# A change to a kernel

A Trainium2 kernel in raw Bass. Each change is traced through the code before it is run; then its result is given, and at the end why.

## The inputs

The reference program's inputs, by name, type and shape:

~~~text
L0_attn_x: float32 [8, 256, 128]
L0_attn_Wq: float32 [128, 128]
L0_attn_bq: float32 [128]
L0_attn_Wk: float32 [128, 128]
L0_attn_bk: float32 [128]
L0_attn_Wv: float32 [128, 128]
L0_attn_bv: float32 [128]
L0_attn_Wo: float32 [128, 128]
L0_attn_bo: float32 [128]
L0_ffn_wg: float32 [64, 128]
L0_ffn_shared_w1: float32 [768, 128]
L0_ffn_shared_w2: float32 [128, 384]
L0_ffn_expert_w1: float32 [64, 768, 128]
L0_ffn_expert_w2: float32 [64, 128, 384]
L1_attn_Wq: float32 [4, 128, 128]
L1_attn_bq: float32 [4, 128]
L1_attn_Wk: float32 [4, 128, 128]
L1_attn_bk: float32 [4, 128]
L1_attn_Wv: float32 [4, 128, 128]
L1_attn_bv: float32 [4, 128]
L1_attn_Wo: float32 [4, 128, 128]
L1_attn_bo: float32 [4, 128]
L1_attn_W1: float32 [4, 128, 512]
L1_attn_b1: float32 [4, 512]
L1_attn_W2: float32 [4, 512, 128]
L1_attn_b2: float32 [4, 128]
L1_attn_ln1_s: float32 [4, 128]
L1_attn_ln1_b: float32 [4, 128]
L1_attn_ln2_s: float32 [4, 128]
L1_attn_ln2_b: float32 [4, 128]
L1_attn_lnf_s: float32 [128]
L1_attn_lnf_b: float32 [128]
L1_ffn_w_router: float32 [128]
L1_ffn_w_block: float32 [128, 128]
~~~

## The kernel

This version passes the check below. Parts that the changes do not touch are left out, as marked.

~~~python
from contextlib import ExitStack
import numpy as np
import concourse.bass as bass
from concourse import mybir
ALU = mybir.AluOpType
ACT = mybir.ActivationFunctionType
AX = mybir.AxisListType
F32 = mybir.dt.float32
F16 = mybir.dt.float16
I32 = mybir.dt.int32
U32 = mybir.dt.uint32
P = 128
D = 128
# ... lines 14 to 16 left out
GT = 4
GROUP = GT * P
GROUPS = TOK // GROUP
HEADS, DH = 16, 8
NE, TOPK, CAP, FFN = 64, 8, 160, 384
FB = FFN // P
# ... lines 23 to 33 left out
C_HEAD = 0
C_SEL = C_HEAD + HEADS
C_ID = C_SEL + 32 * DH
# ... lines 37 to 45 left out
def constants():
# ... lines 47 to 49 left out
    same_head = (r[:, None] // DH) == (r[None, :] // DH)
    c[:, C_BLK:C_BLK + P] = same_head
    c[:, C_HEAD:C_HEAD + HEADS] = (r[:, None] // DH) == np.arange(HEADS)[None, :]
    for e in range(DH):
# ... lines 54 to 60 left out
    half = D // 2
    freq = np.exp(np.arange(half, dtype=np.float32) * np.float32(-np.log(10000.0) / (half - 1))).astype(np.float32)
# ... lines 63 to 73 left out
        self.eng, self.sem, self.n, self.off = eng, sem, 0, 0
# ... lines 75 to 79 left out
        self.eng.wait_ge(self.sem, number)
    def loop(self, i, per):
        self.n0, self.per = self.n, per
        self.off = i * per
    def end_loop(self, times):
        assert self.n - self.n0 == self.per, (self.n - self.n0, self.per)
        self.n = self.n0 + times * self.per
        self.off = 0
def program(nc, cst, xt0, xr0, l0w, l0p, l0r, bo0, l0s, ew, l1w, l1p, l1r, fin_r, mod_w, out):
    with ExitStack() as ctx:
        def sb(name, shape, dt=F32):
            return ctx.enter_context(nc.sbuf_tensor(name, [P] + shape, dt))
        sems = {}
        def sem(name):
            if name not in sems:
                sems[name] = ctx.enter_context(nc.semaphore(name))
            return sems[name]
        bank = [ctx.enter_context(nc.psum_tensor(f"bank{i}", [P, 512], F32)) for i in range(8)]
        dispatch_dram = nc.dram_tensor("dispatch_rows", [TOK, ROUTED], F32).ap()
        returned_dram = nc.dram_tensor("returned_rows", [TOK * TOPK, D], F32).ap()
        C = sb("consts", [C_ALL])
        ident = C[:, C_ID:C_ID + P]
        tri16, ones16 = sb("tri16", [P], F16), sb("ones16", [P], F16)
        x1 = sb("x1", [TILES, D])
        x1t = sb("x1t", [TOK])
        shared = sb("shared", [TILES, D])
        logits = sb("logits", [TILES, NE])
        gates = sb("gates", [TILES, NE])
        ring = sb("ring", [RING, 9 * D])
        arena = sb("arena", [ARENA])
        def carve(parts, at=0):
            made = {}
            for name, shape, dt in parts:
                n = int(np.prod(shape))
                words = n if dt != F16 else n // 2
                a = arena[:, at:at + words]
                if dt != F32:
                    a = a.bitcast(dt)
                if len(shape) == 2:
                    a = a.rearrange("p (a b) -> p a b", b=shape[1])
                elif len(shape) == 3:
                    a = a.rearrange("p (a b c) -> p a b c", b=shape[1], c=shape[2])
                made[name] = a
# ... lines 123 to 131 stand in the diff
        kv_bias = sb("kv_bias", [2 * D])
        bo_bc = sb("bo_bc", [D])
        sw = sb("sw", [NE + 9 * D])
        small = sb("small", [1024])
        den = small[:, 0:2 * 64].rearrange("p (u n) -> p u n", u=2)
        rden = small[:, 128:128 + 2 * 64].rearrange("p (u n) -> p u n", u=2)
        low_bits = small[:, 256:512].bitcast(I32)
        replaced = small[:, 768:1024].rearrange("p (i e) -> p i e", e=NE)
        NORMS = {"first": (0, 0), "combine": (0, GROUPS), "final": (0, 2 * GROUPS),
                 "norm1": (1, 0), "second": (1, GROUPS * LAYERS), "norm2": (2, 0), "last": (2, GROUPS * LAYERS)}
        SHIFTS = {"first": ("shift_first_then_combine", 0), "combine": ("shift_first_then_combine", GROUPS - 1),
                  "norm1": ("shift_norm1_then_second", -1), "second": ("shift_norm1_then_second", GROUPS - 1),
                  "norm2": ("shift_late_norm2", 2 - GROUPS * LAYERS), "last": ("shift_last", 0),
                  "final": ("shift_final", 0)}
        stats = sb("stats", [6, GT, 6])
        mv = sb("mv", [6, GT, 2])
        veps = sb("veps", [6, GT])
        rstd = sb("rstd", [6, GT])
        neg_mean, shift = sb("neg_mean", [6, GT]), sb("shift", [6, GT])
        minus_half = sb("minus_half", [GT])
        minus_one = sb("minus_one", [1])
        zeros = sb("zeros", [1024])
        hidden = sb("hidden", [3 * FB, GROUP])
        place16 = sb("place16", [TILES * NE], F16)
        new_token = sb("new_token", [GT * NE], F16)
        a_code, b_code = sb("a_code", [RA * EG], F16), sb("b_code", [RB * NE], F16)
        token16 = hidden[:, 3 * FB - 1].bitcast(F16)
        carry = sb("carry", [2, NE], F16)
        index_parts = sb("index_parts", [2, 4, RB])
        route = small[:, 512:768]
        best8 = sb("best8", [TILES, 8])
        slots = sb("slots", [NEG, 2, RB])
        picked = sb("picked", [4, 2 * RB, EG])
        gather_all, scatter_all = sb("gather_all", [NEG, RB], U32), sb("scatter_all", [NEG, RB], U32)
        slot_gate = sb("slot_gate", [NEG, RB])
        picked_gate = sb("picked_gate", [RB, EG])
        TE = TILES * NE
        R = carve([("a", (NEG, TILES, RA * EG), F16), ("b", (2 * RB, TE), F16), ("mask", (TE,), F16)])
        at_mask = (RA * TE + 2 * RB * TE) // 2
        ai16, bi16 = zeros[:, 0:TE // 2].bitcast(F16), zeros[:, TE // 2:TE].bitcast(F16)
        Z = 2 * D + 1
        LW, LP = 12 * P, 9
        at_relu = ARENA - (2 * FFB * GROUP + 2 * TOPK * D)
        B = carve([("h", (GROUPS, GT, D), F32), ("ht", (GROUPS, GROUP), F32), ("q", (GROUPS, GROUP), F32),
                   ("z", (GROUPS, GT * Z), F32), ("kp", (GROUPS, GT, D), F32), ("eq", (2, GROUP), F32),
                   ("ek", (2, GT, D), F32), ("kvm", (GROUPS, 2 * (D + HEADS)), F32)])
        B.update(carve([("relu", (2, FFB, GROUP), F32)], at_relu))
# ... lines 179 to 190 left out
        flat_hidden = hidden[:].rearrange("p a n -> p (a n)")
        at = 0
        for name, shape in (("xt", (2, EG, RB * RA)), ("yt", (2, RB, P)), ("silu", (2, FB * CAP)), ("prod", (2, FB * CAP))):
            n = int(np.prod(shape))
# ... lines 195 to 198 left out
        assert at <= 3 * FB * GROUP
# ... lines 200 to 204 left out
        def cols(buf, g):
            return buf[:, bass.ds(g * GROUP, GROUP)]
        def bank3(b, n=P):
            return bank[b][:, 0:GT * n].rearrange("p (i n) -> p i n", n=n)
        def norm_stats(v, ch, kind, n, g, src, shifted=False):
# ... lines 210 to 217 left out
            if shifted or kind in ("first", "second", "last"):
                v.tensor_scalar(neg_mean[:, s, :], mv[:, s, :, 0], -1.0, None, ALU.mult)
# ... lines 220 to 227 left out
        def norm_shift(pool, kind, n, g):
# ... lines 229 to 231 left out
            pool.tensor_tensor(shift[:, s, :], neg_mean[:, s, :], rstd[:, s, :], ALU.mult).then_inc(
# ... lines 233 to 240 left out
        def norm_apply(v, kind, n, g, src, dst, done):
# ... lines 242 to 244 left out
            for i in range(GT):
                ins = v.tensor_scalar(dst[:, i, :], src[:, i, :], mv[:, s, i, 0:1], rstd[:, s, i:i + 1],
                                      ALU.subtract, ALU.mult)
# ... lines 248 to 260 left out
        scores = flat_ring[:, at:at + 2 * GROUP].rearrange("p (s n) -> p s n", s=2)
        at += 2 * GROUP
        at_spare = at
        spare = [hidden[:].rearrange("p a n -> p (a n)")[:, TOPK * D * k:TOPK * D * (k + 1)] for k in range(4)]
# ... lines 265 to 289 left out
                for j in range(GROUPS):
                    slot(l * GROUPS + (j - 1), GROUPS - 1 + j, l)
            if body:
                body(None)
            slot(ITEMS - 1, ITEMS - 1, 1)
            tail()
        def item(k, back):
            return 0 <= k - back < ITEMS
        def layer_of(l, k, back):
            return l + ((k - back) // GROUPS - 1)
        def layer_col(l, k):
            return layer_cols[:, bass.ds(l, 1), k:k + 1].rearrange("p a n -> p (a n)")
        def zrow(g):
            return B["z"][:, g].rearrange("p (i n) -> p i n", n=Z)
        def kvm(g):
            return B["kvm"][:, g].rearrange("p (b n) -> p b n", b=2)
        logits_i = logits[:].rearrange("p i e -> p (i e)").bitcast(I32)
        xt, w0 = A["xt"], A["w"]
        W_Q, W_K, W_O = 0, P, 3 * P
        head = C[:, C_HEAD:C_HEAD + HEADS]
        E_ORDER = (0, 2, 4, 6, 1, 3, 5, 7)
        CUMS = 1 + DH
        BY_V = 2
        TAKEN = 3.0e38
        minus_top, top_sum, inv_sum = route[:, 0:16], route[:, 16:32], route[:, 32:48]
        best_exp = route[:, 64:192].rearrange("p (i k) -> p i k", k=TOPK)
        taken = route[:, 192:256]
        def hidden_banks(m):
            return ((0, 2), (5, 6), (3, 4), (5, 6), (0, 2), (3, 4))[m]
        FOUND = ((0,), (1,), (2, 3), (4, 5), (6, 7))
        def call_of(Q):
            return [Q // 2 in qs for qs in FOUND].index(True)
        def slot_bank(call):
            return bank[(1, 6)[call % 2]]
        def group_of(buf, g):
            return buf[:, GT * NE * g:GT * NE * g + GT * NE]
        def key_value_parts(g, odd, t):
            out = A["kvp"][:, g % 2, t, :].rearrange("p (e o h d) -> p o e h d", o=2, h=HEADS, d=DH)[:, odd]
            kp = A["kp"][:, g % 2, t, :].rearrange("p (h d) -> p h d", d=DH)
            val = A["z"][:, g % 2, t, D:2 * D].rearrange("p (e o h) -> p o e h", o=2, h=HEADS)[:, odd]
            return (out, kp.unsqueeze(1).to_broadcast([P, DH // 2, HEADS, DH]),
                    val.unsqueeze(3).to_broadcast([P, DH // 2, HEADS, DH]))
        def products_done(g, odd):
# ... lines 333 to 339 stand in the diff
            sp.dma_start(cols(xt, 0), cols(xt0, 0)).then_inc(sem("first_in"), 16)
            sp.dma_start(l0ps[:], l0p).then_inc(sem("l0p_then_mod_in"), 16)
            sp.dma_start(kv_bias[:], l0r.partition_broadcast(P)).then_inc(sem("l0p_then_mod_in"), 16)
            sp.dma_start(C[:, 0:C_BLK], cst[:, 0:C_BLK]).then_inc(sem("first_consts_in"), 16)
            sp.dma_start(cols(xt, 1), cols(xt0, 1)).then_inc(sem("second_xt_then_qkv_in"), 16)
            sp.dma_start(w0[:, W_O:], l0w[:, W_O:]).then_inc(sem("wo_then_o_in"), 16)
            sp.dma_start(xr[:], xr0).then_inc(sem("xr_then_fin_in"), 16)
            sp.dma_start(xt[:, 2 * GROUP:], xt0[:, 2 * GROUP:]).then_inc(sem("xt_then_up_in"), 16)
            sp.dma_start(sw[:], l0s).then_inc(sem("sw_then_down_in"), 16)
            sp.dma_start(C[:, C_BLK:], cst[:, C_BLK:]).then_inc(sem("consts_in"), 16)
            for j in range(RING):
                sp.dma_start(ring[:, j, :], ew[j]).then_inc(sem(f"expert_then_tile_in{j}"), 16)
            sp.wait_ge(sem("zeros_ready"), 1)
            zrows = returned_dram.rearrange("(n p r) d -> n p (r d)", p=P, r=8)
            for n in range(TOK * TOPK // (8 * P)):
                sp.dma_start(zrows[n], zeros[:]).then_inc(sem("zeroed"), 16)
            rows = dispatch_dram.rearrange("(i p) c -> p i c", p=P)
            for g in range(GROUPS):
                sp.wait_ge(sem("x1_ready"), g + 1)
                sp.dma_start(rows[:, GT * g:GT * g + GT, 0:D], tiles(x1, g)).then_inc(sem("rows_out"), 16)
                if g:
                    sp.wait_ge(sem("gates_ready"), g)
                    sp.dma_start(rows[:, GT * (g - 1):GT * g, D:ROUTED], tiles(gates, g - 1)).then_inc(sem("rows_out"), 16)
            sp.wait_ge(sem("gates_ready"), GROUPS)
            sp.dma_start(rows[:, GT * (GROUPS - 1):, D:ROUTED], tiles(gates, GROUPS - 1)).then_inc(sem("rows_out"), 16)
            for n in range(RING, NE):
                sp.wait_ge(sem("expert_mm"), n - RING + LAG + 1)
                sp.dma_start(ring[:, n % RING, :], ew[n]).then_inc(sem(f"expert_then_tile_in{n % RING}"), 16)
            sp.wait_ge(sem("rows_mm"), NE + LAG - 1)
            sp.dma_start(w_qkv, l1w[0][:, 0:3 * P]).then_inc(sem("second_xt_then_qkv_in"), 16)
            sp.dma_start(layer_cols[:], l1p).then_inc(sem("cols_in"), 16)
            sp.dma_start(lrows, l1r.rearrange("l a d -> l (a d)").partition_broadcast(P)).then_inc(sem("rows_in"), 16)
            sp.dma_start(w_o, l1w[0][:, 3 * P:4 * P]).then_inc(sem("wo_then_o_in"), 16)
            mine = returned_dram.rearrange("(i p k) d -> i p (k d)", p=P, k=TOPK)
            for u in range(BACK):
                sp.wait_ge(sem(f"scattered{u}"), 16 * RB * len(range(u, NEG, BACK)))
            for i in range(TILES):
                sp.dma_start(spare[i], mine[i]).then_inc(returned_in(i)[0], 16)
            sp.dma_start(w_up, l1w[0][:, 4 * P:8 * P]).then_inc(sem("xt_then_up_in"), 16)
            sp.dma_start(w_down, l1w[0][:, 8 * P:12 * P]).then_inc(sem("sw_then_down_in"), 16)
            sp.dma_start(mod_sb, mod_w).then_inc(sem("l0p_then_mod_in"), 16)
            sp.dma_start(fin_rows, fin_r.rearrange("a d -> (a d)").partition_broadcast(P)).then_inc(sem("xr_then_fin_in"), 16)
            with sp.Fori(1, LAYERS) as l:
# ... lines 383 to 396 left out
        def _(pe):
            cum, ones = C[:, C_CUM:C_CUM + P], C[:, C_ONES:C_ONES + P]
            tile_of = lambda t: slice(P * t, P * t + P)
            def project_first(g):
# ... lines 401 to 411 left out
                for h in range(2):
# ... lines 413 to 417 left out
                        pe.wait_ge(sem("x1t_ready"), g - 2)
                    for t in range(2):
                        mm = pe.matmul(bank[1 + h][:, 2 * D * t:2 * D * t + 2 * D],
                                       xt[:, GROUP * g + P * (2 * h + t):GROUP * g + P * (2 * h + t) + P],
                                       w0[:, W_K:W_K + 2 * D], start=True, stop=True)
                    mm.then_inc(sem("kv_mm"), 1)
            def sum_keys(g):
                pe.wait_ge(sem("kp0_ready"), g + 1)
                if g:
                    pe.wait_ge(sem("cum_read"), CUMS * g - 2)
                to = bank[3 + CUMS * g % 3]
                for t in range(GT):
                    if t % 2:
                        pe.matmul(to[:, tile_of(t)], A["kp"][:, g % 2, t - 1, :], ones, start=True, stop=False)
                    mm = pe.matmul(to[:, tile_of(t)], A["kp"][:, g % 2, t, :], cum, start=(t % 2 == 0), stop=True)
                mm.then_inc(sem("cum_mm"), 1)
            def sum_products(g, k):
                c = CUMS * g + 1 + k
                e = E_ORDER[k]
                pe.wait_ge(sem("kvp_ready"), products_done(g, e % 2))
                if g == 0:
                    pe.wait_ge(sem("kvp_v_ready"), BY_V)
                if c >= 3:
                    pe.wait_ge(sem("cum_read"), c - 2)
                for t in range(GT):
                    mm = pe.matmul(bank[3 + c % 3][:, tile_of(t)], A["kvp"][:, g % 2, t, P * e:P * e + P], cum,
                                   start=True, stop=True)
                mm.then_inc(sem("cum_mm"), 1)
            def first_state(g):
                if g + 1 < GROUPS:
                    pe.wait_ge(sem("z0_ready"), 2 * (g + 1) + 1)
                else:
                    pe.wait_ge(sem("inv_den_ready"), g)
                for b in range(2):
                    mm = pe.matmul(bank[1][:, P * b:P * b + P], A["kp"][:, g % 2, 2 * b, :],
                                   A["z"][:, g % 2, 2 * b, D:2 * D], start=True, stop=True)
                mm.then_inc(sem("state0_mm"), 1)
            def denominators(g):
                pe.wait_ge(sem("cum_read"), CUMS * g + 1)
                if g + 1 < GROUPS:
                    pe.wait_ge(sem("q_parts"), g + 2)
                else:
# ... lines 460 to 476 stand in the diff
                for b in range(2):
                    pe.matmul(bank[6][:, tile_of(2 * b + 1)], A["kvm"][:, b, :], A["q"][:, g % 2, tile_of(2 * b + 1)],
                              start=False, stop=False)
            def turn_denominators(g):
                pe.wait_ge(sem("wide_ready"), g + 1)
                pe.wait_ge(sem("kvm0_ready"), g + 1)
                for t in range(GT):
                    mm = pe.transpose(bank[1][:, tile_of(t)], A["wide"][:, t, :], ident)
                mm.then_inc(sem("turned_den"), 1)
            def attention_out(g, to):
                if g == 0:
                    pe.wait_ge(sem("wo_then_o_in"), 16)
                pe.wait_ge(sem("an_ready"), g + 1)
                if to == 7 and g >= 2:
                    pe.wait_ge(sem("rank_read"), g - 1)
                if to == 1:
                    pe.wait_ge(sem("inv_den_ready"), g + 1)
                for t in range(GT):
                    mm = pe.matmul(bank[to][:, tile_of(t)], A["ant"][:, tile_of(t)], w0[:, W_O:W_O + P],
                                   start=True, stop=True)
                mm.then_inc(sem("wo_mm"), 1)
            def turn_x1(g):
                pe.wait_ge(sem("x1_ready"), g + 1)
                if g + 2 < GROUPS:
                    pe.wait_ge(sem("z0_ready"), 2 * (g + 2) + 2)
                elif g + 1 < GROUPS:
                    pe.wait_ge(sem("x1t_ready"), g)
                else:
                    pe.wait_ge(sem("hidden_ready"), 1)
                for t in range(GT):
                    mm = pe.transpose(bank[2][:, tile_of(t)], x1[:, GT * g + t, :], ident)
                mm.then_inc(sem("turned_x1"), 1)
            def route_logits(g):
                if g == 0:
                    pe.wait_ge(sem("sw_then_down_in"), 16)
                pe.wait_ge(sem("x1t_ready"), g + 1)
                if g + 1 < GROUPS:
                    pe.wait_ge(sem("rden_ready"), g + 2)
                else:
                    pe.wait_ge(sem("hidden_read"), 1)
                for t in range(GT):
                    mm = pe.matmul(bank[0][:, NE * t:NE * t + NE], x1t[:, GROUP * g + P * t:GROUP * g + P * t + P],
# ... lines 519 to 528 left out
                mask = R["mask"][:, GT * NE * g:GT * NE * g + GT * NE]
                wide = lambda row, n: row.unsqueeze(1).to_broadcast([P, n, NE])
                pe.matmul(bank[7][:, 0:GT * NE], tri16[:], mask, start=True, stop=False)
                if g:
                    pe.wait_ge(sem("carry_ready"), g)
                    pe.matmul(bank[7][:, 0:GT * NE], ones16[:], wide(carry[:, g % 2, :], GT), start=False, stop=False)
                for t in range(GT - 1):
                    mm = pe.matmul(bank[7][:, NE * (t + 1):NE * GT], ones16[:], wide(mask[:, NE * t:NE * t + NE], GT - 1 - t),
                                   start=False, stop=(t == GT - 2))
                mm.then_inc(sem("rank_mm"), 1)
            sw1, sw2 = sw[:, NE:NE + 2 * FFN], sw[:, NE + 2 * FFN:].rearrange("p (f d) -> p f d", d=D)
            def shared_hidden(g, f):
                m = FB * g + f
                if m == 0:
                    pe.wait_ge(sem("logits_ready"), GROUPS - 1)
                    pe.wait_ge(sem("x1t_ready"), GROUPS - 1)
                elif m < 3:
                    pe.wait_ge(sem("cum_read"), CUMS * GROUPS)
                    pe.wait_ge(sem("an_ready"), GROUPS)
                elif m == 4:
                    pe.wait_ge(sem("logits_ready"), GROUPS)
                    pe.wait_ge(sem("x1t_ready"), GROUPS)
                else:
                    pe.wait_ge(sem("hidden_ready"), m - 1 if m == 3 else m - 2)
                up, plain = hidden_banks(m)
                pe.matmul(bank[up][:], sw1[:, P * (FB + f):P * (FB + f) + P], cols(x1t, g), start=True, stop=True)
                pe.matmul(bank[plain][:], sw1[:, P * f:P * f + P], cols(x1t, g), start=True, stop=True).then_inc(
                    sem("hidden_mm"), 1)
            def shared_rows(g):
                pe.wait_ge(sem("hidden_ready"), (g + 1) * FB)
                if g:
                    pe.wait_ge(sem("shared_ready"), g)
                else:
                    pe.wait_ge(sem("rank_read"), GROUPS)
                for t in range(GT):
                    for f in range(FB):
                        mm = pe.matmul(bank[7][:, P * t:P * t + P], hidden[:, FB * g + f, P * t:P * t + P],
                                       sw2[:, f, :], start=(f == 0), stop=(f == FB - 1))
                mm.then_inc(sem("shared_mm"), 1)
            pe.wait_ge(sem("first_in"), 32)
            project_first(0)
            pe.wait_ge(sem("first_consts_in"), 16)
            for g in range(GROUPS):
# ... lines 572 to 600 stand in the diff
                shared_hidden(0, f)
            turn_x1(GROUPS - 1)
            route_logits(GROUPS - 1)
            shared_hidden(1, 0)
            ranks(GROUPS - 1)
            shared_hidden(1, 1)
            a16 = R["a"]
            b16 = R["b"].rearrange("p b (i e) -> p b i e", e=NE)
            def find_slots(call):
                if call >= 2:
                    pe.wait_ge(sem("slots_read"), call - 1)
                if call == 1:
                    pe.wait_ge(sem("hidden_ready"), 4)
                for k, q in enumerate(FOUND[call]):
                    pe.wait_ge(sem("one_hots_ready"), 2 * q + 2)
                    for u in range(2):
                        at = 2 * RB * EG * (2 * k + u)
                        lo = EG * (2 * q + u)
                        for i in range(TILES):
                            mm = pe.matmul(slot_bank(call)[:, at:at + 2 * RB * EG], a16[:, 2 * q + u, i, :],
                                           b16[:, :, i, lo:lo + EG], start=(i == 0), stop=(i == TILES - 1))
                mm.then_inc(sem("slots_mm"), 1)
            find_slots(0)
            shared_rows(0)
            shared_hidden(1, 2)
            find_slots(1)
            shared_rows(1)
            for call in range(2, len(FOUND)):
                find_slots(call)
            def turn_inputs(Q, c):
                if c == 0:
                    pe.wait_ge(sem(f"gathered{Q % GOT}"), 16 * RB * (Q // GOT + 1))
                    if Q >= 3:
                        pe.wait_ge(sem("back_read"), 2 * (Q - 3) + 1)
                else:
                    if Q >= 3:
                        pe.wait_ge(sem("back_read"), 2 * (Q - 3) + 2)
                    elif Q == 0:
                        pe.wait_ge(sem("slots_read"), len(FOUND) - 1)
                for k, b in enumerate(REST if c else FIRST):
                    mm = pe.transpose(bank[6 if c else 7][:, P * k:P * k + P], got[Q % GOT][:, b, 0:D], ident)
                return mm
            def turn_results(Q, c):
# ... lines 644 to 662 left out
            def expert_result(n):
# ... lines 664 to 666 left out
                for f in range(FB):
                    mm = pe.matmul(bank[4 + n % 2][:, 0:CAP], ring[:, n % RING, P * (2 * FB + f):P * (2 * FB + f) + P],
                                   E["prod"][:, n % 2, CAP * f:CAP * f + CAP], start=(f == 0), stop=(f == FB - 1))
# ... lines 670 to 695 left out
            def turn_late(g):
                for t in range(GT):
                    mm = pe.transpose(bank[4 + g % 2][:, tile_of(t)], x1[:, GT * g + t, :], ident)
# ... lines 699 to 709 left out
            def late_rows(g):
                pe.wait_ge(sem("hidden_ready"), (g + 1) * FB)
                for t in range(GT):
                    for f in range(FB):
                        mm = pe.matmul(bank[4 + g % 2][:, tile_of(t)], late[FB * (g - SOON) + f][:, tile_of(t)],
# ... lines 715 to 763 left out
            def attend(n, k, g):
# ... lines 765 to 767 left out
                for t in range(GT):
                    mm = pe.matmul(bank[6 + t // 2][:, (D + HEADS) * (t % 2):(D + HEADS) * (t % 2 + 1)],
                                   B["q"][:, g, P * t:P * t + P], kvm(g)[:, t // 2, :], start=True, stop=True)
# ... lines 771 to 839 left out
            def own_scores(g):
# ... lines 841 to 843 left out
                for t in range(GT):
                    mm = pe.transpose(bank[own_bank(g)][:, tile_of(t)], scores[:, g % 2, tile_of(t)], ident)
# ... lines 846 to 902 left out
            def sum_rows(i, b, t):
                landed, count = returned_in(i)
                pe.wait_ge(landed, count)
                for k in range(TOPK):
                    mm = pe.matmul(bank[b][:, tile_of(t)], ident, spare[i][:, D * k:D * k + D], start=(k == 0),
# ... lines 908 to 939 left out
        def _(act):
            def parts_of_q(g):
# ... lines 942 to 944 left out
                act.activation(A["eq"], bank[0][:], ACT.Exp, bias=l0ps[:, 0:1])
                act.activation(A["rq"], bank[0][:], ACT.Relu, bias=l0ps[:, 0:1]).then_inc(sem("q_parts"), 1)
            def exp_of_k(g):
# ... lines 948 to 950 left out
                act.activation(A["ek"], A["z"][:, g % 2, :, 0:D], ACT.Exp, bias=minus_one[:]).then_inc(sem("ek0_ready"), 1)
            def widen_denominators(g):
# ... lines 953 to 955 left out
                act.activation(A["wide"].rearrange("p i (e h) -> p i e h", h=HEADS),
                               rden[:, g % 2].rearrange("p (i h) -> p i h", h=HEADS).unsqueeze(2).to_broadcast(
                                   [P, GT, DH, HEADS]), ACT.Copy).then_inc(sem("wide_ready"), 1)
            def keep_denominators(g):
                act.wait_ge(sem("turned_den"), g + 1)
                if g:
                    act.wait_ge(sem("an_ready"), g)
                act.activation(A["inv"], bank[1][:], ACT.Copy).then_inc(sem("inv_den_ready"), 1)
# ... lines 964 to 985 left out
            def shared_silu(m):
                act.wait_ge(sem("hidden_mm"), m + 1)
                act.activation(hidden[:, m, :], bank[hidden_banks(m)[0]][:], ACT.Silu).then_inc(sem("hidden_read"), 1)
# ... lines 989 to 999 left out
            for g in range(GROUPS):
# ... lines 1001 to 1003 left out
                if g:
                    norm_apply_scalar(act, "first", g - 1, g - 1, A["xs"], tiles(x1, g - 1), "x1_ready")
# ... lines 1006 to 1024 left out
            norm_apply_scalar(act, "first", GROUPS - 1, GROUPS - 1, A["xs"], tiles(x1, GROUPS - 1), "x1_ready")
# ... lines 1026 to 1193 left out
        def _(pool):
# ... lines 1195 to 1205 left out
            def key_values(g, odd, which):
                for t in which:
                    pool.tensor_tensor(*key_value_parts(g, odd, t), ALU.mult).then_inc(sem("kvp_ready"), 1)
# ... lines 1209 to 1217 left out
            for g in range(GROUPS):
# ... lines 1219 to 1222 left out
                if g + 1 < GROUPS:
                    pool.wait_ge(sem("kp0_ready"), g + 2)
                    if g >= 1:
                        pool.wait_ge(sem("cum_mm"), CUMS * g)
# ... lines 1227 to 1311 left out
                pool.tensor_tensor(tiles(x2, g), tiles(x2, g), fin_rows[:, D:2 * D].unsqueeze(1).to_broadcast([P, GT, D]),
                                   ALU.add).then_inc(sem("plus_lnf"), 1)
            def scale_shift(kind, done, f):
                if f >= 2:
                    pool.wait_ge(sem(done), f - 1)
                norm_rstd(pool, kind, f, f)
                norm_shift(pool, kind, f, f)
            def tail():
                last, g = ITEMS - 1, GROUPS - 1
                norm_rstd(pool, "norm2", last - 1, g - 1)
                norm_shift(pool, "norm2", last - 1, g - 1)
                add_b2(last - 1, g - 1, LAYERS - 1)
                scale_shift("second", "x3_ready", 0)
                norm_rstd(pool, "norm2", last, g)
                norm_shift(pool, "norm2", last, g)
                add_b2(last, g, LAYERS - 1)
                norm_rstd(pool, "final", 1, 1)
                scale_shift("second", "x3_ready", 1)
                norm_rstd(pool, "final", 2, 2)
                scale_shift("second", "x3_ready", 2)
                norm_rstd(pool, "final", 3, 3)
                scale_shift("second", "x3_ready", 3)
                scale_shift("last", "out_ready", 0)
                scale_shift("last", "out_ready", 1)
                scale_shift("last", "out_ready", 2)
                scale_shift("last", "out_ready", 3)
            pool.wait_ge(sem("rows_in"), 16)
            pipeline(pool, fill, slot, tail)
        @block.vector
        def _(v):
            ch = Chain(v, sem("vector_step"))
            v.wait_ge(sem("l0p_then_mod_in"), 32)
            ch.after(ch.did(v.tensor_scalar(kv_bias[:, 0:D], kv_bias[:, 0:D], 1.0, None, ALU.add)))
            def add_kv_bias(g):
                if g >= 2:
                    v.wait_ge(sem("kvp_ready"), products_done(g - 2, 1))
                    v.wait_ge(sem("state0_mm"), g - 1)
                for h in range(2):
                    v.wait_ge(sem("kv_mm"), 2 * g + h + 1)
                    v.tensor_tensor(A["z"][:, g % 2, 2 * h:2 * h + 2, :],
                                    bank[1 + h][:].rearrange("p (i n) -> p i n", i=2),
                                    kv_bias[:].unsqueeze(1).to_broadcast([P, 2, 2 * D]), ALU.add).then_inc(
                        sem("z0_ready"), 1)
# ... lines 1355 to 1361 stand in the diff
                v.wait_ge(sem("ek0_ready"), g + 1)
                if g >= 2:
                    v.wait_ge(sem("kvp_ready"), products_done(g - 2, 1))
                    v.wait_ge(sem("cum_mm"), CUMS * (g - 2) + 1)
                v.scalar_tensor_tensor(A["kp"][:, g % 2], A["ek"], 1.0, A["z"][:, g % 2, :, 0:D], ALU.min,
                                       ALU.max).then_inc(sem("kp0_ready"), 1)
            def times_query(g, k):
# ... lines 1369 to 1377 stand in the diff
                v.tensor_tensor(A["kvm"].rearrange("p b (e h) -> p b e h", h=HEADS),
                                bank[1][:, 0:2 * D].rearrange("p (b e h) -> p b e h", b=2, h=HEADS),
# ... lines 1380 to 1392 stand in the diff
                v.tensor_tensor(A["ant"], bank[6][:], A["inv"], ALU.mult).then_inc(sem("an_ready"), 1)
            def first_residual(g):
                v.wait_ge(sem("wo_mm"), g + 1)
                v.wait_ge(sem("xr_ready"), g + 1)
                if g:
                    v.wait_ge(sem("x1_ready"), g)
                v.tensor_tensor(A["xs"], bank3(7 if g < GROUPS - 1 else 1), tiles(xr, g), ALU.add).then_inc(sem("xs_ready"), 1)
                v.wait_ge(sem("xs_ready"), g + 1)
                norm_stats(v, ch, "first", g, g, A["xs"])
            def best_of(g):
                v.wait_ge(sem("logits_ready"), g + 1)
                for i in range(GT * g, GT * g + GT):
                    k = ch.did(v.max(best8[:, i, :], logits[:, i, :]))
                ch.after(k)
                v.tensor_scalar(minus_top[:, GT * g:GT * g + GT], tiles(best8, g)[:, :, 0], -1.0, None, ALU.mult)
                v.tensor_tensor(tiles(best_exp, g), tiles(best8, g), tiles(best8, g)[:, :, 0:1].to_broadcast([P, GT, TOPK]),
                                ALU.subtract).then_inc(sem("best_ready"), 1)
            def masks_of(g):
                for t in range(GT):
                    k = ch.did(v.match_replace(replaced[:, t, :], best8[:, GT * g + t, :], logits[:, GT * g + t, :], TAKEN))
                ch.after(k)
                v.tensor_scalar(group_of(R["mask"], g), small[:, 768:1024], 0.5 * TAKEN, None, ALU.is_gt).then_inc(
                    sem("masks_ready"), 1)
            def places_of(g):
                mask = group_of(R["mask"], g)
                v.wait_ge(sem("masks_ready"), g + 1)
                if g == 0:
                    v.wait_ge(sem("starts_ready"), 1)
                v.tensor_tensor_scan(group_of(place16, g), new_token[:], mask, 0.0, ALU.mult, ALU.add)
                if g < GROUPS - 1:
                    if g >= 2:
                        v.wait_ge(sem("rank_mm"), g)
                    ch.after(ch.did(v.tensor_reduce(taken, mask.rearrange("p (i e) -> p e i", i=GT), AX.X, ALU.add)))
                    if g:
                        ins = v.tensor_tensor(carry[:, (g + 1) % 2, :], taken, carry[:, g % 2, :], ALU.add)
                    else:
                        ins = v.tensor_copy(carry[:, 1, :], taken)
                    ins.then_inc(sem("carry_ready"), 1)
            def invert_sums(g):
                v.wait_ge(sem("best_exp_ready"), g + 1)
                ch.after(ch.did(v.tensor_reduce(top_sum[:, GT * g:GT * g + GT], tiles(best_exp, g), AX.X, ALU.add)))
                ch.after(ch.did(v.tensor_scalar(top_sum[:, GT * g:GT * g + GT], top_sum[:, GT * g:GT * g + GT],
                                                float(np.finfo(np.float32).eps), None, ALU.max)))
                v.reciprocal(inv_sum[:, GT * g:GT * g + GT], top_sum[:, GT * g:GT * g + GT]).then_inc(
                    sem("inv_sum_ready"), 1)
            def split_ranks(g):
# ... lines 1439 to 1442 left out
                v.scalar_tensor_tensor(group_of(logits_i, g), bank[7][:, 0:GT * NE], -float(BIAS), group_of(R["mask"], g),
                                       ALU.add, ALU.mult).then_inc(sem("rank_read"), 1)
# ... lines 1445 to 1455 left out
            for t in range(GT - BY_V, GT):
                v.tensor_tensor(*key_value_parts(0, 0, t), ALU.mult).then_inc(sem("kvp_v_ready"), 1)
# ... lines 1458 to 1492 left out
            def shared_product(m):
                v.wait_ge(sem("hidden_read"), m + 1)
                v.tensor_tensor(hidden[:, m, :], bank[hidden_banks(m)[1]][:], hidden[:, m, :], ALU.mult).then_inc(
# ... lines 1496 to 1511 left out
            def high_tables(first, last, low=0, high=TILES):
# ... lines 1513 to 1518 left out
                ch.after(ch.did(v.tensor_tensor(b_out[:, RB:2 * RB, ts, es], hit,
                                                place[:, ts, es].unsqueeze(1).to_broadcast(wide), ALU.mult)))
                ch.after(ch.did(v.tensor_tensor(hit, hit, token[:, ts, es].unsqueeze(1).to_broadcast(wide), ALU.mult)))
            def indices(call):
# ... lines 1523 to 1525 left out
                v.tensor_tensor(picked[:, 0:n], slot_bank(call)[:, 0:2 * RB * EG * n].rearrange(
                    "p (u b e) -> p u b e", u=n, e=EG), own.unsqueeze(1).unsqueeze(1).to_broadcast([P, n, 2 * RB, EG]),
                    ALU.mult).then_inc(sem("slots_read"), 1)
# ... lines 1529 to 1534 left out
                v.scalar_tensor_tensor(t8, tok1, float(TOPK), place1, ALU.mult, ALU.add)
                ch.after(ch.did(v.tensor_scalar(pad, tok1, 0.0, float(SKIP + TOPK + 1), ALU.is_equal, ALU.mult)))
# ... lines 1537 to 1578 left out
            def gates_of(Q):
                v.tensor_tensor(picked_gate[:], got[Q % GOT][:, :, D + EG * Q:D + EG * Q + EG],
                                own.unsqueeze(1).to_broadcast([P, RB, EG]), ALU.mult).then_inc(sem("picked_gates"), 1)
                v.wait_ge(sem("picked_gates"), Q + 1)
                v.tensor_reduce(slot_gate[:, Q, :], picked_gate[:], AX.X, ALU.add).then_inc(sem("slot_gate_ready"), 1)
            def product(n):
                v.wait_ge(sem("silu_ready"), n + 1)
                v.tensor_tensor(E["prod"][:, n % 2, :], bank[2 * (n % 2)][:, 0:FB * CAP], E["silu"][:, n % 2, :],
                                ALU.mult).then_inc(sem("prod_g_ready"), 1)
            def rows_back(Q, c):
# ... lines 1589 to 1595 left out
                v.tensor_tensor(E["back"][:, Q % BACK, blocks[0]:blocks[0] + nb, :],
                                bank[6 if c else 7][:, 0:P * nb].rearrange("p (b d) -> p b d", d=D),
                                gate.unsqueeze(2).to_broadcast([P, nb, D]), ALU.mult).then_inc(sem("back_read"), 1)
# ... lines 1599 to 1628 left out
            def late_product(m):
                v.wait_ge(sem("hidden_read"), m + 1)
                v.tensor_tensor(late[m - FB * SOON], bank[2 * (m % 2)][:], late[m - FB * SOON], ALU.mult).then_inc(
# ... lines 1632 to 1679 left out
            def begin_state(g):
# ... lines 1681 to 1683 left out
                for h in range(2):
                    ins = v.scalar_tensor_tensor(state[:, GT * g + 2 * h:GT * g + 2 * h + 2, :],
                                                 x2[:, GT * g + 2 * h:GT * g + 2 * h + 2, :], root_d, pe_rows,
                                                 ALU.mult, ALU.add)
# ... lines 1688 to 1703 left out
            def mask_kv(n, g):
                v.wait_ge(sem("kvsum_mm"), n + 1)
                kvs = bank[5][:, 0:2 * (D + 1)].rearrange("p (b n) -> p b n", b=2)
                v.tensor_tensor(kvm(g)[:, :, 0:D], kvs[:, :, 0:D], blk.unsqueeze(1).to_broadcast([P, 2, D]), ALU.mult)
                v.tensor_tensor(kvm(g)[:, :, D:D + HEADS], head.unsqueeze(1).to_broadcast([P, 2, HEADS]),
                                kvs[:, :, D:D + 1].to_broadcast([P, 2, HEADS]), ALU.mult).then_inc(
                    sem("kvm_ready"), 1)
            def divide(n, g):
# ... lines 1712 to 1719 left out
                for h in range(2):
                    ins = v.tensor_tensor(
                        H[:, g, 2 * h:2 * h + 2, :].rearrange("p i (h d) -> p i h d", d=DH),
                        parts[h][:, :, 0:D].rearrange("p i (h d) -> p i h d", d=DH),
                        rden1[:, s, 2 * h:2 * h + 2, :].unsqueeze(3).to_broadcast([P, 2, HEADS, DH]), ALU.mult)
# ... lines 1725 to 1736 left out
            def scale_and_shift_first():
                v.wait_ge(sem("xr_then_fin_in"), 32)
                v.wait_ge(sem("centered"), 1)
                ch.after(ch.did(v.tensor_tensor(H[:, 0], H[:, 0], fin_rows[:, 0:D].unsqueeze(1).to_broadcast([P, GT, D]),
                                                ALU.mult)))
                v.wait_ge(sem("plus_lnf"), 1)
                return ch.did(v.tensor_tensor(H[:, 0], H[:, 0], tiles(x2, 0), ALU.add))
            def scale_final(g):
                b = 2 * NORMS["final"][0] + g % 2
                for t in range(GT):
                    k = ch.did(v.scalar_tensor_tensor(H[:, g, t, :], tiles(state, g)[:, t, :], mv[:, b, t, 0:1],
                                                      fin_rows[:, 0:D], ALU.subtract, ALU.mult))
                return k
            def shift_final(g, scaled):
# ... lines 1751 to 1754 left out
                for t in range(GT):
                    k = ch.did(v.scalar_tensor_tensor(H[:, g, t, :], H[:, g, t, :], rstd[:, b, t:t + 1],
                                                      tiles(x2, g)[:, t, :], ALU.mult, ALU.add))
# ... lines 1758 to 1888 left out
def pack(inputs):
# ... lines 1890 to 1892 left out
    by_value = lambda m: m.reshape(-1, HEADS, DH).transpose(0, 2, 1).reshape(-1, D)
    wv, bv = by_value(a["L0_attn_Wv"].T), by_value(a["L0_attn_bv"])[0]
    wo = a["L0_attn_Wo"].T.reshape(HEADS, DH, D).transpose(1, 0, 2).reshape(D, D)
# ... lines 1896 to 1929 left out
~~~

## The check

Each version is built for the chip and then run in the instruction-level simulator with its race detector on. The run must end, and the outputs must be finite and agree with the reference within bounds. A version can fail by a data race, a semaphore race, a deadlock, NaN or inf, wrong values, a read of memory that it has not written, or a refusal by the build. The simulator fills memory that was never written with NaN and refuses most reads of bytes that still belong to an earlier tile.

## Change 1, to the kernel above

~~~diff
--- before.py
+++ after.py
@@ -123,9 +123,10 @@
                 at += words
             assert at <= ARENA, at
             return made
+        PRODS = 7
         A = carve([("xt", (TOK,), F32), ("w", (4 * P,), F32), ("z", (2, GT, 2 * D), F32), ("kp", (2, GT, D), F32),
                    ("ek", (GT, D), F32), ("q", (2, GROUP), F32), ("eq", (GROUP,), F32), ("rq", (GROUP,), F32),
-                   ("kvp", (2, GT, DH * D), F32), ("prod", (4, GROUP), F32), ("kvm", (2, D), F32),
+                   ("kvp", (2, GT, DH * D), F32), ("prod", (PRODS, GROUP), F32), ("kvm", (2, D), F32),
                    ("wide", (GT, D), F32), ("inv", (GROUP,), F32), ("ant", (GROUP,), F32), ("xs", (GT, D), F32)])
         xr = shared
         l0ps = sb("l0ps", [1])
@@ -333,7 +334,7 @@
             own = [GT - BY_V, GT] if g == 0 else [GT, GT]
             return (2 * GT - BY_V + 2 * GT * (g - 1) if g else 0) + own[0] + (own[1] if odd else 0)
         def sums_after(c):
-            return 5 * (c // CUMS) + 1 + (c % CUMS + 1) // 2
+            return 3 * (c // CUMS) + 1 + (c % CUMS + 3) // 4
         @block.sync
         def _(sp):
             sp.dma_start(w0[:, 0:W_O], l0w[:, 0:W_O]).then_inc(sem("first_in"), 16)
@@ -460,17 +461,18 @@
                     pe.wait_ge(sem("logits_ready"), g - 1)
                 for t in range(GT):
                     mm = pe.matmul(bank[0][:, HEADS * t:HEADS * t + HEADS],
-                                   A["prod"][:, CUMS * g % 4, tile_of(t)], head, start=True, stop=True)
+                                   A["prod"][:, CUMS * g % PRODS, tile_of(t)], head, start=True, stop=True)
                 mm.then_inc(sem("sums_mm"), 1)
-            def sum_heads(g, k):
-                pe.wait_ge(sem("cum_read"), CUMS * g + 1 + 2 * (k + 1))
-                if k == 0 and g:
-                    pe.wait_ge(sem("an_ready"), g)
-                for i in (2 * k, 2 * k + 1):
+            def sum_heads(g, half):
+                if half == 0:
+                    if g:
+                        pe.wait_ge(sem("an_ready"), g)
+                pe.wait_ge(sem("cum_read"), CUMS * g + 1 + 4 * (half + 1))
+                for i in range(4 * half, 4 * half + 4):
                     e = E_ORDER[i]
                     j = e // 2
                     mm = pe.matmul(bank[6][32 * j:32 * j + 32, :], C[:, C_SEL + 32 * e:C_SEL + 32 * e + 32],
-                                   A["prod"][:, (CUMS * g + 1 + i) % 4, :], start=(k < 2), stop=(k >= 2))
+                                   A["prod"][:, (CUMS * g + 1 + i) % PRODS, :], start=(half == 0), stop=(half == 1))
                 mm.then_inc(sem("sums_mm"), 1)
             def add_state(g):
                 pe.wait_ge(sem("kvm0_ready"), g + 1)
@@ -572,29 +574,29 @@
                 if g + 1 < GROUPS:
                     project_first(g + 1)
                 if g:
-                    attention_out(g - 1, 7)
+                    sum_heads(g - 1, 1)
                 sum_keys(g)
                 first_state(g)
+                if g:
+                    attention_out(g - 1, 7)
                 for k in range(3):
                     sum_products(g, k)
                 if g >= 2:
                     ranks(g - 2)
                 denominators(g)
-                sum_heads(g, 0)
                 sum_products(g, 3)
                 sum_products(g, 4)
                 if g:
                     turn_x1(g - 1)
-                sum_heads(g, 1)
+                sum_heads(g, 0)
                 if g:
                     route_logits(g - 1)
                 sum_products(g, 5)
                 add_state(g)
                 turn_denominators(g)
                 sum_products(g, 6)
-                sum_heads(g, 2)
                 sum_products(g, 7)
-                sum_heads(g, 3)
+            sum_heads(GROUPS - 1, 1)
             ranks(GROUPS - 2)
             attention_out(GROUPS - 1, 1)
             for f in range(FB):
@@ -1355,7 +1357,7 @@
             def query(g):
                 v.wait_ge(sem("q_parts"), g + 1)
                 if g >= 2:
-                    v.wait_ge(sem("sums_mm"), 5 * (g - 1))
+                    v.wait_ge(sem("sums_mm"), 3 * (g - 1))
                 v.scalar_tensor_tensor(A["q"][:, g % 2], A["eq"], 1.0, A["rq"], ALU.min, ALU.add).then_inc(
                     sem("q0_ready"), 1)
             def key(g):
@@ -1369,9 +1371,9 @@
                 c = CUMS * g + k
                 v.wait_ge(sem("cum_mm"), c + 1)
                 v.wait_ge(sem("q0_ready"), g + 1)
-                if c >= 4:
-                    v.wait_ge(sem("sums_mm"), sums_after(c - 4))
-                v.tensor_tensor(A["prod"][:, c % 4, :], bank[3 + c % 3][:], A["q"][:, g % 2], ALU.mult).then_inc(
+                if c >= PRODS:
+                    v.wait_ge(sem("sums_mm"), sums_after(c - PRODS))
+                v.tensor_tensor(A["prod"][:, c % PRODS, :], bank[3 + c % 3][:], A["q"][:, g % 2], ALU.mult).then_inc(
                     sem("cum_read"), 1)
             def mask_state(g):
                 v.wait_ge(sem("state0_mm"), g + 1)
@@ -1380,13 +1382,13 @@
                                 head.unsqueeze(1).unsqueeze(1).to_broadcast([P, 2, DH, HEADS]), ALU.mult).then_inc(
                     sem("kvm0_ready"), 1)
             def invert_denominators(g):
-                v.wait_ge(sem("sums_mm"), 5 * g + 1)
+                v.wait_ge(sem("sums_mm"), 3 * g + 1)
                 if g >= 2:
                     v.wait_ge(sem("wide_ready"), g - 1)
                 ch.after(ch.did(v.tensor_scalar(den[:, g % 2], bank[0][:, 0:GT * HEADS], EPS_ATTN, None, ALU.max)))
                 v.reciprocal(rden[:, g % 2], den[:, g % 2]).then_inc(sem("rden_ready"), 1)
             def divide_first(g):
-                v.wait_ge(sem("sums_mm"), 5 * g + 5)
+                v.wait_ge(sem("sums_mm"), 3 * g + 3)
                 v.wait_ge(sem("inv_den_ready"), g + 1)
                 if g:
                     v.wait_ge(sem("wo_mm"), g)
~~~

### Trace

1. Hunks in order.
 - `PRODS = 7`: `A["prod"]` goes from 4 to 7 slots of `GROUP` floats, which moves `kvm`, `wide`, `inv`, `ant`, `xs` up in `arena`.
 - `sums_after`: three increments of `sums_mm` per group instead of five.
 - `denominators`: slot index modulo 7.
 - `sum_heads`: two halves of four matmuls into bank 6.
 - PE loop: the second half moves to the next trip; `attention_out(g - 1, 7)` moves behind `first_state(g)`; a final `sum_heads(GROUPS - 1, 1)` is added.
 - `query`, `times_query`, `invert_denominators`, `divide_first`: new `sums_mm` thresholds and slot indices.

2. Count of `sums_mm`. PE order gives `denominators(g)`, `sum_heads(g, 0)`, then `sum_heads(g, 1)` at the head of trip g+1, before `denominators(g+1)`. Values are 3g+1, 3g+2, 3g+3. `sums_after(c)`, with r = c % 9: r=0 gives 3//4=0, so 3g+1; r=1..4 gives 3g+2; r=5..8 gives 3g+3. Every slot's reader is matched. `query(g)` waits for 3(g-1), the end of group g-2, which last read `A["q"][g % 2]` in `denominators` and `sum_heads` terms; the count is right.

3. Can the seven-slot ring lock PE and Vector against each other? c=7 needs sums 1; c=8 needs sums 2, which is `sum_heads(0, 0)` and needs `cum_read` 5. `sum_heads(0, 1)` needs `cum_read` 9, which c=8 supplies. c=12 needs 3, issued before `sum_keys(1)`. c=16 needs 4, which is `denominators(1)` at `cum_read` 10. c=17 needs 5, which is `sum_heads(1, 0)` at `cum_read` 14; products up to c=14 are already issued on PE by then. Last trip: c=35 needs `sums_after(28)` = 11, `sum_heads(3, 0)`, wanting `cum_read` 32. No cycle in these lines.

4. Bank 6 accumulation. `E_ORDER` starts 0, 2, 4, 6, so j = 0..3: half 0 touches each 32-partition quadrant once with `start=True`. `add_state` then accumulates with `start=False`, and half 1 adds e = 1, 3, 5, 7. The Trainium skill's PSUM page says the clear covers the bank in the quadrants written, and only the first matmul there clears. The result is the same sum as before. Half 0 still waits `an_ready` g, so bank 6 has been read by `divide_first(g-1)`. This closes.

5. Does the later `attention_out` create a cycle? It now follows `sum_keys(g)` (`kp0_ready` g+1) and `first_state(g)` (`z0_ready` 2(g+1)+1, in the last trip `inv_den_ready` g). `first_residual(g-1)` waits `wo_mm` g. If Vector issued `first_residual(g-1)` ahead of `add_kv_bias(g+1)` or `key(g)`, it would hang. Vector's loop order is in left-out lines, so this stays open and is not counted as found.

6. Where do the moved buffers land? GROUPS is 4 (the tail runs groups 0..3), so TOK=2048 and TILES=16. Words of A in order: xt to 2048, w 2560, z 4608, kp 5632, ek 6144, q 7168, eq 7680, rq 8192, kvp 16384. The new prod is 3584 words, to 19968; kvm 20224, wide 20736, inv 21248, ant 21248..21760, xs 21760..22272. The old end was 20736.

7. Who else lives in the arena at that time? `R = carve([...])` also starts at 0, and `at_mask = (RA * TE + 2 * RB * TE) // 2`. TE = 16*64 = 1024. `FOUND` runs q to 7 and `find_slots` uses index 2q+u, so NEG=16 and EG=4. Four experts of 160 slots are 640 rows: RB=5 blocks of 128, hence RA=32 and RA*EG=128. So at_mask = (32768+10240)/2 = 21504, and the mask holds 512 words, 21504..22016.
 The old A ended 768 words below the mask. The new A covers it: masks of groups 0 and 1 (21504..21760) are the upper half of `ant`, and masks of groups 2 and 3 (21760..22016) are the lower half of `xs`.

8. Are these bytes live at the same time? `masks_of(g)` writes the mask after `logits_ready` g+1, and `ranks(g-2)` reads it inside the PE loop. `divide_first(g)` writes `ant` for every group, and `attention_out` reads it. Trip 2: `attention_out(1, 7)` reads all of `ant`, then `ranks(0)` reads mask 0. Mask 0 has to be written between `route_logits(0)` in trip 1 and `ranks(0)` in trip 2. `divide_first(1)` falls in that same window.

9. Which wait separates them? `best_of(0)` waits only `logits_ready`, and `masks_of` adds only chain waits on its own results. Neither waits `wo_mm`, which shows PE has finished reading `ant`. If `masks_of(0)` is issued after `divide_first(1)` and before `first_residual(1)`, Vector writes words that PE may be reading: an unordered write against a read. If `masks_of(0)` comes before `divide_first(1)`, float32 attention values overwrite float16 flags before `ranks(0)`, and ranks go wrong in an ordered way. A mask written behind `first_residual(1)`'s `wo_mm` wait escapes both. The same choice recurs for mask 1 and `ant` of group 2.

10. Later readers. `split_ranks(g)` and `places_of(g)` also read the mask on Vector, so `divide_first(2)` or `first_residual(3)` ahead of them would spoil it too. `first_residual(3)` waits `wo_mm` 4, which PE reaches only after `ranks(2)`, so the PE read of mask 2 is ordered; the Vector reads depend on the unseen order. Masks 2 and 3 against ScalarE's reads of `xs`: logits of the same group follow `x1_ready`, which closes that pair.

11. Does the carve assertion refuse it? `assert at <= ARENA` now needs ARENA >= 22272. R proves only 22016; ARENA's definition is left out. A refusal at build is possible but cannot be formed from printed lines.

12. Weighing. Semaphore arithmetic and PSUM accumulation hold. The overlap of the mask with `ant` and `xs` is certain from the printed layout. Its most likely first sign is the unordered mask write against PE's read of `ant`, reported as a data race; spoiled ranks or the carve assertion come next, and a hang from step 5 is less likely. A pass would need every mask write and read to fall in gaps that the hidden Vector order happens to leave. The forecast is a data race.

Verdict before the run: it fails with a data race (chance of passing: 14 in 100).

### Result

The version produced NaN or inf.

~~~text
NonfiniteError: arena has 514 nan elements, 1.568603515625%
~~~

## Trying a fix

Steps 7 and 9, ordered branch: 32768 elements are 128 partitions by 256, one group's float16 mask; about 1/64 NaN, here 514, fits float32 bits of `ant` there. The repair must keep seven slots and return `ant` and `xs` below the mask; `hidden` rows 0 to 2 serve.

~~~diff
--- before.py
+++ after.py
@@ -124,8 +124,8 @@
             assert at <= ARENA, at
             return made
-        PRODS = 7
+        PRODS, HELD = 7, 4
         A = carve([("xt", (TOK,), F32), ("w", (4 * P,), F32), ("z", (2, GT, 2 * D), F32), ("kp", (2, GT, D), F32),
                    ("ek", (GT, D), F32), ("q", (2, GROUP), F32), ("eq", (GROUP,), F32), ("rq", (GROUP,), F32),
-                   ("kvp", (2, GT, DH * D), F32), ("prod", (PRODS, GROUP), F32), ("kvm", (2, D), F32),
+                   ("kvp", (2, GT, DH * D), F32), ("prod", (HELD, GROUP), F32), ("kvm", (2, D), F32),
                    ("wide", (GT, D), F32), ("inv", (GROUP,), F32), ("ant", (GROUP,), F32), ("xs", (GT, D), F32)])
         xr = shared
@@ -334,4 +334,7 @@
             own = [GT - BY_V, GT] if g == 0 else [GT, GT]
             return (2 * GT - BY_V + 2 * GT * (g - 1) if g else 0) + own[0] + (own[1] if odd else 0)
+        def prod_at(c):
+            k = c % PRODS
+            return A["prod"][:, k, :] if k < HELD else hidden[:, k - HELD, :]
         def sums_after(c):
             return 3 * (c // CUMS) + 1 + (c % CUMS + 3) // 4
@@ -462,5 +465,5 @@
                 for t in range(GT):
                     mm = pe.matmul(bank[0][:, HEADS * t:HEADS * t + HEADS],
-                                   A["prod"][:, CUMS * g % PRODS, tile_of(t)], head, start=True, stop=True)
+                                   prod_at(CUMS * g)[:, tile_of(t)], head, start=True, stop=True)
                 mm.then_inc(sem("sums_mm"), 1)
             def sum_heads(g, half):
@@ -473,5 +476,5 @@
                     j = e // 2
                     mm = pe.matmul(bank[6][32 * j:32 * j + 32, :], C[:, C_SEL + 32 * e:C_SEL + 32 * e + 32],
-                                   A["prod"][:, (CUMS * g + 1 + i) % PRODS, :], start=(half == 0), stop=(half == 1))
+                                   prod_at(CUMS * g + 1 + i), start=(half == 0), stop=(half == 1))
                 mm.then_inc(sem("sums_mm"), 1)
             def add_state(g):
@@ -1374,5 +1377,5 @@
                 if c >= PRODS:
                     v.wait_ge(sem("sums_mm"), sums_after(c - PRODS))
-                v.tensor_tensor(A["prod"][:, c % PRODS, :], bank[3 + c % 3][:], A["q"][:, g % 2], ALU.mult).then_inc(
+                v.tensor_tensor(prod_at(c), bank[3 + c % 3][:], A["q"][:, g % 2], ALU.mult).then_inc(
                     sem("cum_read"), 1)
             def mask_state(g):
~~~

The arena layout returns to an end of 20736, below the mask at 21504. `shared_silu` overwrites `hidden` rows 0 to 2 only after `hidden_mm`, which PE raises behind `sum_heads(GROUPS - 1, 1)`, so the last product reads are ordered. The remaining risks are an unseen early use of these rows and a wait cycle late in the loop. Group 0's logits needed `attention_out(0, 7)`, so the first moved call did not hang. A pass is more likely. Chance of passing: 80 in 100.

The patched version passed the check.

The pass bears out the overlap and shows that the moved `attention_out` does not hang; it does not show which buffer spoiled the mask. "bits of `ant`" is a likely reading that rests on left-out Vector order, since `xs` covers masks 2 and 3. The patch cures the fault, adds no wait and keeps all seven slots, three of them in `hidden`. "must" is too strong: any space apart from the live mask and every other buffer live at the same time serves. It was not run on a chip.

## Why change 1 failed

The deciding rule comes from the code: the carves of `A` and `R` both default to `at=0`, so two live buffers in `arena` must not share words. Before the change only layout protected these lines: `A` ended at 20736, 768 words below the mask, and no wait was needed between them. By the printed layout a chip in the same order would also read attention or residual floats as flags, so it is harmed.

The trace in hindsight. Steps 6 to 8 reached the overlap; step 12 ranked its consequence wrongly. It called an "unordered mask write against PE's read of `ant`" the most likely first sign, though step 9 had left both Vector orders open.

Step 9's other branch stopped at "ranks go wrong in an ordered way". It never asked what float32 bits mean when read as `F16`: the low halves are nearly random, and some have the all-ones exponent, whichever of `ant` or `xs` does the overwriting. The printed dtypes show that this branch ends in NaN rather than merely finite wrong values. For `ant`, PE's reads are ordered too, since `attention_out` waits `an_ready` before `ranks` on the same queue.

Step 5's possible hang is not a fault: the patched version keeps that PE order and ran to its end. Step 11's refusal did not occur; the build accepted the size. Step 2 names the wrong readers of `A["q"]`: `denominators` and `sum_heads` read the products, while `times_query` and `add_state` read `A["q"]`. Its count still holds, because `add_state(g - 2)` comes before `sum_heads(g - 2, 1)` on the PE queue, and `sum_heads(g - 2, 1)` waits for `cum_read` 9(g-2)+9, which the last `times_query` of group g-2 raises.

To carry over. When a buffer grows inside an arena that several `carve` calls lay out, compare its new range, and that of each buffer it moves, with every buffer live at the same time in the other layouts. If an overwritten buffer is fp16 and the writer float32, expect NaN from the low halves.
